# A change to a kernel

A Trainium2 kernel in raw Bass. Each change is traced through the code before it is run; then its result is given, and at the end why.

## The inputs

From the reference program:

~~~python
kernel_name = 'mk_decoder_postln_d4_seqx_r8_3918d8'
~~~

The reference program's inputs, by name, type and shape:

~~~text
x: float32 [8, 128, 256]
ctx_2048: float32 [8, 128, 256]
mask_BxS2_bk0: bool [8, 128]
L0_attn_w_qkv: float32 [3072, 256]
L0_attn_w_proj: float32 [256, 2048]
L0_xattn_Wq: float32 [512, 256]
L0_xattn_Wk: float32 [256, 64]
L0_xattn_Wv: float32 [256, 64]
L0_xattn_Wsk: float32 [256, 64]
L0_xattn_Wsv: float32 [256, 64]
L0_xattn_Wo: float32 [256, 256]
L0_ffn_weight: float32 [256, 256]
L0_ffn_lora_A: float32 [8, 16, 256]
L0_ffn_lora_B: float32 [8, 256, 16]
L0_ffn_router_w: float32 [8, 256]
L1_attn_Wq: float32 [256, 2048]
L1_attn_Wk: float32 [256, 2048]
L1_attn_Wv: float32 [256, 2048]
L1_attn_Wo: float32 [2048, 256]
L1_attn_lambda_init: float32 [16]
L1_xattn_gamma: float32 []
L1_ffn_gate_w: float32 [32, 256]
L1_ffn_Wg: float32 [32, 256, 96]
L1_ffn_Wu: float32 [32, 256, 96]
L1_ffn_Wd: float32 [32, 96, 256]
L1_ffn_cWg: float32 [16, 256, 128]
L1_ffn_cWu: float32 [16, 256, 128]
L1_ffn_cWd: float32 [16, 128, 256]
L2_attn_Wq: float32 [256, 256]
L2_attn_bq: float32 [256]
L2_attn_Wk: float32 [256, 256]
L2_attn_bk: float32 [256]
L2_attn_Wv: float32 [256, 256]
L2_attn_bv: float32 [256]
L2_attn_Wo: float32 [256, 256]
L2_attn_bo: float32 [256]
L2_xattn_w: float32 [256]
L2_xattn_u: float32 [256]
L2_ffn_Wg: float32 [16, 256]
L2_ffn_W1: float32 [16, 176, 256]
L2_ffn_W2: float32 [16, 256, 176]
L2_ffn_W3: float32 [16, 176, 256]
L2_ffn_W1s: float32 [352, 256]
L2_ffn_W2s: float32 [256, 352]
L2_ffn_W3s: float32 [352, 256]
L3_attn_in_proj_w: float32 [256, 1024]
L3_attn_conv_w: float32 [512, 1, 4]
L3_attn_conv_b: float32 [512]
L3_attn_x_proj_w: float32 [512, 160]
L3_attn_dt_proj_w: float32 [128, 512]
L3_attn_dt_proj_b: float32 [512]
L3_attn_out_proj_w: float32 [512, 256]
L3_attn_A_log: float32 [512, 16]
L3_attn_D_param: float32 [512]
L3_ffn_gate_w: float32 [8, 256]
L3_ffn_w1: float32 [8, 128, 256]
L3_ffn_w2: float32 [8, 256, 128]
L3_ffn_w3: float32 [8, 128, 256]
L3_ffn_sw1: float32 [128, 256]
L3_ffn_sw2: float32 [256, 128]
L3_ffn_sw3: float32 [128, 256]
~~~

## The kernel

This version passes the check below. Parts that the changes do not touch are left out, as marked.

~~~python
from collections import namedtuple
from contextlib import ExitStack
import numpy as np
import concourse.bass as bass
from concourse import mybir
F32 = mybir.dt.float32
F32R = mybir.dt.float32r
BF16 = mybir.dt.bfloat16
U16 = mybir.dt.uint16
I32 = mybir.dt.int32
U8 = mybir.dt.uint8
ALU = mybir.AluOpType
# ... lines 13 to 51 left out
LW, SW = 640, 768
def bits(a):
    return (np.ascontiguousarray(a, np.float32).view(np.uint32) >> 16).astype(np.uint16)
def constants():
# ... lines 56 to 96 left out
    for n, v in (("order", 128 * TILES + np.arange(4)), ("large", LW * ex), ("small", SW * (ex // 2)),
# ... lines 98 to 134 left out
    def wait_ge(self, sem, value):
        if value > self.seen.get(sem, 0):
            self.seen[sem] = value
            self.e.wait_ge(sem, value)
# ... lines 139 to 159 left out
def build(nc, A, out):
    with ExitStack() as ctx:
# ... lines 162 to 179 left out
        with nc.sbuf_tensor("WL", [128, 32 * LW], F32) as WL:
# ... lines 181 to 183 left out
        with nc.sbuf_tensor("AR1", [128, 12288], F32) as AR1:
            pass
        with nc.sbuf_tensor("R1", [128, 12288], F32R) as R1:
            pass
        with nc.sbuf_tensor("R2", [128, 7168], F32R) as R2:
            with nc.sbuf_tensor("AR2", [128, 5120], F32) as AR2:
# ... lines 190 to 224 left out
        s_rf, s_zero, s_large, s_late, s_scat = s_c, s_al, s_n, s_y, sem("s_scat")
        s_rot = sem("s_rot")
        s_xg, s_put, s_z = s_sh, [sem(f"s_put{i}") for i in range(2)], s_b + [sem(f"s_z{i}") for i in range(5)]
        xs = nc.dram_tensor("xs", (33 * REGION, ROW), F32).ap()
        zs = nc.dram_tensor("zs", (128 * TILES + 4096, 256), F32).ap()
# ... lines 230 to 353 left out
        class GroupedAttention:
            def __init__(self, l):
# ... lines 356 to 369 left out
                self.WH, self.WL = rounded.ring(2, 1280), rounded.ring(2, 1280)
# ... lines 371 to 407 left out
            def pe_job(self, e, job):
# ... lines 409 to 427 left out
                else:
# ... lines 429 to 433 left out
                    wh, wl = self.half(self.WH[g % 2], o, size), self.half(self.WL[g % 2], o, size)
# ... lines 435 to 606 left out
            def pool(self, e):
                T = self.T
                def split(g):
                    for src, o, part in self.parts(g):
# ... lines 611 to 614 left out
                        e.tt(self.half(self.WL[g % 2], o, n), src, self.half(self.WH[g % 2], o, n),
# ... lines 616 to 1107 left out
        class DifferenceAttention:
            SUMMED = 55
            def __init__(self, l):
# ... lines 1111 to 1125 left out
                self.WH, self.WL = rounded.take(1536), rounded.take(1536)
# ... lines 1127 to 1182 left out
            def pe_job(self, e, job):
# ... lines 1184 to 1192 left out
                elif job[0] == "v":
# ... lines 1194 to 1196 left out
                    wh, wl = self.part(self.WH, 2), self.part(self.WL, 2)
# ... lines 1198 to 1202 left out
                else:
# ... lines 1204 to 1207 left out
                    wh, wl = self.part(self.WH, i), self.part(self.WL, i)
# ... lines 1209 to 1390 left out
            def pool_split(self, e, g, i):
# ... lines 1392 to 1394 left out
                e.tt(self.part(self.WL, i), self.parts(g)[i], self.part(self.WH, i), ALU.subtract).then_inc(T.wl.sem, 1)
# ... lines 1396 to 1796 left out
        class Experts:
# ... lines 1798 to 1802 left out
            def __init__(self, l, units, free, turn, entries, scaled_in):
# ... lines 1804 to 1817 left out
                self.WH, self.WL = rounded.ring(4, 768), rounded.ring(4, 768)
# ... lines 1819 to 1870 left out
            def pe_into(self, e, i, what, o, free, done):
                T = self.T
                u, n = self.steps[i]
                wh, wl = self.WH[u % 4], self.WL[u % 4]
# ... lines 1875 to 1889 left out
            def pe_down(self, e, i):
                T = self.T
                u, n = self.steps[i]
                wh, wl = self.WH[u % 4][:, 512:768], self.WL[u % 4][:, 512:768]
# ... lines 1894 to 2074 left out
            def pool_split(self, e, u):
# ... lines 2076 to 2078 left out
                e.tt(self.WL[u % 4], self.weights(u), self.WH[u % 4], ALU.subtract).then_inc(T.wl.sem, 1)
# ... lines 2080 to 2084 left out
        class DispatchedExperts:
# ... lines 2086 to 2124 left out
            def sp_constants(self, e):
                e.e.dma_start(self.rf, A["rf"]).then_inc(s_rf, 16)
                e.e.dma_start(self.rb.bitcast(U16), A["rb"]).then_inc(s_rf, 16)
            def sp_zero(self, e, regions):
                for x in regions:
                    e.e.dma_start(xs[REGION * x:REGION * (x + 1), :], A["zero"]).then_inc(s_zero, 16)
# ... lines 2131 to 2138 left out
            def sp(self, e):
                T = self.T
                for k, o in ((9, 0), (7, 4096), (8, 8192)):
                    e.wait_ge(*released[k])
                    e.e.dma_start(WL[:, o:o + 4096], A["gl"][:, o:o + 4096]).then_inc(s_large, 16)
                e.wait_ge(*N[3].added.at(8))
                e.e.dma_start(AR1[:, :], A["gs"]).then_inc(s_large, 16)
                e.wait_ge(*T.tabled.at(1))
                for i in range(TILES):
                    self.sp_load(e, i)
                    if i == 8:
                        layers[6].sp_weights(e)
                for i in range(2):
                    e.wait_ge(s_put[i], 16 * ((TILES + 1 - i) // 2))
                for b in range(8):
                    e.e.dma_start(self.G[b], zs[128 * TILES + 512 * b:128 * TILES + 512 * (b + 1), :].rearrange("(p j) n -> p (j n)", j=4)).then_inc(s_z[b], 16)
            def pe_logits(self, e, b):
                e.wait_ge(s_c, 48)
                need_xt(e, self.l, b)
                if b >= 5:
                    e.wait_ge(*layers[4].T.exped.at(64))
                e.mm(self.place(b), XT[:, 0, tok(b)], self.router[:, 0:32], True, False)
                e.mm(self.place(b), XT[:, 1, tok(b)], self.router[:, 32:64], False, True).then_inc(self.T.logits.sem, 1)
            def pe_rank(self, e, b):
                T = self.T
                e.wait_ge(s_rf, 48 + 32)
                e.wait_ge(*T.chosen.at(b + 1))
                e.mm(self.place(b), self.rbc("tri"), self.mk[:, b], True, False)
                if b == 1:
                    e.mm(self.place(b), self.rbc("ones"), self.mk[:, 0], False, False)
                if b > 1:
                    e.wait_ge(*T.counted.at(b - 1))
                    e.mm(self.place(b), self.rbc("ones"), self.macc[b % 2], False, False)
                e.mm(self.place(b), self.rbc("ones"), self.rbc("region"), False, True).then_inc(T.ranked.sem, 1)
            def pe_need_bank(self, e, b):
                e.wait_ge(*self.T.slots.at(min(b, 5)))
            def pe_totals(self, e):
                T = self.T
                e.wait_ge(*T.counted.at(7))
                e.mm(banks[0][:, 0:32], self.rbc("ones"), self.macc[0], True, True).then_inc(T.totals.sem, 1)
            def pe_starts(self, e):
                e.wait_ge(*self.T.widened.at(1))
                tp(e, banks[1][:, 0:TILES], self.wide[0:TILES, :]).then_inc(self.T.startsup.sem, 1)
            def pe_offsets(self, i):
                why = "offsets are made of an expert's number"
                _, at = nc.values_load_multi_w_load_instructions(
                    self.tab[i:i + 1, 0:2], engines=[mybir.EngineType.PE], min_val=0, max_val=31 * LW,
                    skip_runtime_bounds_check_because=why)
                return at[0], nc.s_assert_within(at[1], 0, 15 * SW, skip_runtime_bounds_check_because=why)
            def pe_turn_x(self, e, i):
                T = self.T
                e.wait_ge(s_xg[i % 3], 16 * (i // 3 + 1))
                e.wait_ge(*T.xcopied.at(i - 1))
                o = banks[6][:, 256 * (i % 2):256 * (i % 2 + 1)]
                tp(e, o[:, 0:128], self.xg[i % 3][:, 0:128])
                tp(e, o[:, 128:256], self.xg[i % 3][:, 128:256]).then_inc(T.xupright.sem, 1)
            def gates(self, i):
                return banks[2 + i % 2][:, 0:448].rearrange("p (t n) -> p t n", t=2)
            def pe_gate(self, e, i, at):
                T, x, o = self.T, self.xt[i % 2], self.gates(i)
                e.wait_ge(*T.xcopied.at(i + 1))
                e.wait_ge(*T.prod.at(i - 1))
                for c in range(2):
                    e.mm(o[:, :, 0:96], x[:, tok(c)], WL[:, bass.ds(at[0] + 192 * c, 192)], c == 0, c == 1)
                for c in range(2):
                    t = e.mm(o[:, :, 96:224], x[:, tok(c)], AR1[:, bass.ds(at[1] + 256 * c, 256)], c == 0, c == 1)
                t.then_inc(T.gate.sem, 1)
            def pe_turn_a(self, e, i):
                T, a = self.T, self.a[i % 2]
                e.wait_ge(*T.prod.at(i + 1))
                e.wait_ge(*T.acopied.at(i))
                o = banks[4][:, 256 * (i % 2):256 * (i % 2 + 1)]
                tp(e, o[0:96, 0:128], a[:, 0:96])
                tp(e, o[:, 128:256], a[:, 96:224]).then_inc(T.aturned.sem, 1)
            def pe_down(self, e, i, at):
                T = self.T
                e.wait_ge(*T.acopied.at(i + 1))
                e.wait_ge(*T.ycopied.at(i))
                o = banks[5][:, 256 * (i % 2):256 * (i % 2 + 1)]
                e.mm(o, self.aL[i % 2][0:96, :], WL[0:96, bass.ds(at[0] + 384, 256)], True, False)
                e.mm(o, self.aS[i % 2], AR1[:, bass.ds(at[1] + 512, 256)], False, True).then_inc(T.down.sem, 1)
            def pe(self, e):
                T = self.T
                self.pe_rank(e, 7)
                self.pe_totals(e)
                e.wait_ge(s_large, 16 + 64)
                e.wait_ge(*T.tabled.at(1))
                self.pe_starts(e)
                at = {0: self.pe_offsets(0)}
                self.pe_turn_x(e, 0)
                for s in range(TILES + 1):
                    if s == LATE:
                        e.wait_ge(s_late, 32 + 16)
                    if s >= 1:
                        self.pe_turn_a(e, s - 1)
                    if s < TILES:
                        self.pe_gate(e, s, at[s])
                    if s + 1 < TILES:
                        at[s + 1] = self.pe_offsets(s + 1)
                        self.pe_turn_x(e, s + 1)
                    if s >= 1:
                        self.pe_down(e, s - 1, at.pop(s - 1))
                for b in range(4):
                    pe_turn_state(e, self.l, b)
            def dve_keep(self, e, b):
                T = self.T
                e.wait_ge(*T.logits.at(b + 1))
                e.e.tensor_copy(self.lg[:, b], self.place(b)).then_inc(T.kept.sem, 1)
            def dve_choose(self, e, b):
                T = self.T
                if b == 0:
                    e.wait_ge(s_rf, 48 + 32)
                    e.e.memset(self.pad[:, 32:40], -BIG).then_inc(e.sem, e.up())
                    e.e.memset(self.cut, -BIG).then_inc(e.sem, e.up())
                    e.e.tensor_copy(XX[:, :, 264:265], self.rfc("tag").unsqueeze(2)).then_inc(e.sem, e.up())
                e.wait_ge(*T.kept.at(b + 1))
                e.ts(self.pad[:, 0:32], self.lg[:, b], CLAMP, ALU.min).then_inc(e.sem, e.up())
                e.settle()
                e.e.max(self.best, self.pad[:, 0:32]).then_inc(e.sem, e.up())
                e.settle()
                e.e.tensor_copy(self.cut[:, 0:4], self.best[:, 0:4]).then_inc(e.sem, e.up())
                e.settle()
                e.e.match_replace(self.pad, self.cut, self.pad, BIG).then_inc(e.sem, e.up())
                e.settle()
                e.ts(self.mk[:, b], self.pad[:, 0:32], BIG, ALU.is_equal).then_inc(T.chosen.sem, 1)
                if b > 0:
                    e.wait_ge(*T.chosen.at(b + 1))
                    e.wait_ge(*T.ranked.at(b))
                    e.wait_ge(*T.counted.at(b - 1))
                    e.tt(self.macc[(b + 1) % 2], self.mk[:, 0] if b == 1 else self.macc[b % 2], self.mk[:, b],
                         ALU.add).then_inc(T.counted.sem, 1)
            def dve_slots(self, e, b):
                T = self.T
                e.wait_ge(*T.ranked.at(b + 1))
                e.tt(self.mS[:, b], self.place(b), self.mk[:, b], ALU.mult).then_inc(e.sem, e.up())
                e.settle()
                e.e.max(XX[:, b, 256:264], self.mS[:, b]).then_inc(e.sem, e.up())
                e.settle()
                e.ts(self.rows[:, b], self.ids(b), -1.0, ALU.add).then_inc(T.slots.sem, 1)
            def dve_table(self, e):
                T = self.T
                e.e.memset(self.edge[:, 0:1], 0.0).then_inc(e.sem, e.up())
                e.wait_ge(*T.totals.at(1))
                e.ts(self.n, banks[0][:, 0:32], 127.0, ALU.add).then_inc(e.sem, e.up())
                e.settle()
                e.ts(self.n, self.n, 7, ALU.logical_shift_right).then_inc(e.sem, e.up())
                e.settle()
                e.ts(self.t, self.n, 1.0, ALU.max).then_inc(e.sem, e.up())
                e.settle()
                e.scan(self.edge[:, 1:33], self.t, self.t, 0.0, ALU.add, ALU.max).then_inc(e.sem, e.up())
                e.settle()
                e.ts(self.below, self.edge, self.rfc("place"), ALU.is_le).then_inc(e.sem, e.up())
                e.st3(self.back, self.edge[:, 0:32], -128.0, self.rfc("region"), ALU.mult, ALU.add).then_inc(e.sem, e.up())
                e.settle()
                e.tt(self.hit, self.below[:, 0:32], self.below[:, 1:33], ALU.subtract).then_inc(e.sem, e.up())
                e.settle()
                p = self.prod.rearrange("p (x e) -> p x e", x=3)
                e.tt(p[:, 0], self.hit, self.rfc("large"), ALU.mult).then_inc(e.sem, e.up())
                e.tt(p[:, 1], self.hit, self.rfc("small"), ALU.mult).then_inc(e.sem, e.up())
                e.st3(p[:, 2], self.back, self.rfc("row"), self.hit, ALU.add, ALU.mult).then_inc(e.sem, e.up())
                e.settle()
                e.red(self.offsets, p, ALU.add).then_inc(e.sem, e.up())
                e.settle()
                e.tt(self.tab, self.offsets, self.rfc("spare"), ALU.add).then_inc(T.tabled.sem, 1)
                e.ts(self.wide, self.offsets[:, 2:3].broadcast_to([128, 128]), 32.0 * REGION, ALU.add).then_inc(T.widened.sem, 1)
            def dve_own(self, e):
                e.wait_ge(*self.T.startsup.at(1))
                e.ts(self.own, banks[1][:, 0:TILES], self.rfc("own"), ALU.add).then_inc(self.T.owned.sem, 1)
            def over(self, v, n):
                return v.unsqueeze(2).broadcast_to([128, 8, n])
            def dve_less(self, e):
                T = self.T
                e.wait_ge(*T.kept.at(8))
                e.red(self.m, self.lg, ALU.max).then_inc(e.sem, e.up())
                e.settle()
                e.tt(self.ex, self.lg, self.over(self.m, 32), ALU.subtract).then_inc(T.lessmax.sem, 1)
# ... lines 2315 to 2344 left out
                e.wait_ge(*T.aturned.at(i + 1))
                e.wait_ge(*T.down.at(i - 1))
                e.e.tensor_copy(self.aL[i % 2][0:96, :], o[0:96, 0:128])
                e.e.tensor_copy(self.aS[i % 2], o[:, 128:256]).then_inc(T.acopied.sem, 1)
            def dve_prod(self, e, i):
                T, g, a, u = self.T, self.sg[i % 2], self.a[i % 2], self.gates(i)[:, 1]
                e.wait_ge(*T.silued.at(i + 1))
                e.wait_ge(*T.aturned.at(i - 1))
                e.tt(a[:, 0:96], g[:, 0:96], u[:, 0:96], ALU.mult)
                e.st3(a[:, 96:224], g[:, 96:224], 0.05, u[:, 96:224], ALU.mult, ALU.mult).then_inc(T.prod.sem, 1)
            def dve_same(self, e, i):
                e.wait_ge(*self.T.owned.at(1))
                e.wait_ge(s_xg[i % 3], 16 * (i // 3 + 1))
                e.ts(self.same[i % 3], self.xg[i % 3][:, 256:260], self.own[:, i:i + 1], ALU.is_equal).then_inc(e.sem, e.up())
            def dve_direct(self, e, i):
                e.settle()
                e.st3(self.same[i % 3], self.rfc("order"), self.xg[i % 3][:, 264:265], self.same[i % 3], ALU.add,
                      ALU.mult).then_inc(e.sem, e.up())
            def dve_dest(self, e, i):
                T = self.T
                e.settle()
                if i >= 3:
                    e.wait_ge(s_put[(i - 3) % 2], 16 * ((i - 3) // 2 + 1))
                e.red(self.to, self.same[i % 3], ALU.max).then_inc(e.sem, e.up())
                e.settle()
                e.ts(self.dest[i % 3], self.rfc("place"), 128.0 * i, ALU.add, self.to, ALU.max).then_inc(T.directed.sem, 1)
            def dve_combine(self, e, b):
                T, l, y, G = self.T, self.l, Y[:, b, :], self.G[b].rearrange("p (j n) -> p j n", j=4)
                e.wait_ge(*T.shares.at(1))
                e.wait_ge(s_z[b], (96 if b < 3 else 0) + 16)
                need_x(e, l, b)
                for j in range(4):
                    t = e.st3(y, G[:, j, :], self.share[:, b, j:j + 1], y if j else X[:, b, :], ALU.mult, ALU.add)
                    if j < 3:
                        t.then_inc(e.sem, e.up())
                        e.settle()
                t.then_inc(N[l].added.sem, 1)
                e.wait_ge(*N[l].added.at(b + 1))
                e.e.bn_stats(stt[:, b, :], y).then_inc(e.sem, e.up())
                e.settle()
                e.e.bn_aggr(mv[:, b, :], stt[:, b, :]).then_inc(N[l].aggr.sem, 1)
            def dve(self, e):
                self.dve_keep(e, 7)
                self.dve_choose(e, 7)
                self.dve_slots(e, 7)
                self.dve_table(e)
                self.dve_less(e)
                self.dve_own(e)
                for s in range(TILES + 1):
                    if s < TILES:
                        self.dve_same(e, s)
                    if s >= 1:
                        self.dve_copy_a(e, s - 1)
                    if s < TILES:
                        self.dve_direct(e, s)
                        self.dve_prod(e, s)
                        self.dve_dest(e, s)
                    if 4 <= s < 11:
                        self.dve_shares(e, s - 4)
                for b in range(4):
                    self.dve_combine(e, b)
                    if b:
                        dve_norm(e, self.l, b - 1)
                dve_norm(e, self.l, 3)
            def act_copy_x(self, e, i):
                T = self.T
                e.wait_ge(*T.xupright.at(i + 1))
                e.wait_ge(*T.gate.at(i - 1))
                e.e.copy(self.xt[i % 2], banks[6][:, 256 * (i % 2):256 * (i % 2 + 1)]).then_inc(T.xcopied.sem, 1)
            def act_silu(self, e, i):
                T = self.T
                e.wait_ge(*T.gate.at(i + 1))
                e.wait_ge(*T.prod.at(i - 1))
                e.act(self.sg[i % 2], self.gates(i)[:, 0], ACT.Silu).then_inc(T.silued.sem, 1)
            def act_copy_y(self, e, i):
                T = self.T
                e.wait_ge(*T.down.at(i + 1))
                if i >= 2:
                    e.wait_ge(s_put[i % 2], 16 * (i // 2))
                e.e.copy(self.yg[i % 2], banks[5][:, 256 * (i % 2):256 * (i % 2 + 1)]).then_inc(T.ycopied.sem, 1)
            def act(self, e):
                T, l = self.T, self.l
                e.wait_ge(*N[l - 1].added.at(8))
                e.e.dma_start(WL[:, 12288:32 * LW], A["gl"][:, 12288:32 * LW]).then_inc(s_late, 16)
                e.wait_ge(*T.lessmax.at(1))
                e.act(self.ex, self.ex, ACT.Exp).then_inc(T.lexped.sem, 1)
                self.act_copy_x(e, 0)
                for s in range(TILES + 1):
                    if s < TILES:
                        self.act_silu(e, s)
                    if s + 1 < TILES:
                        self.act_copy_x(e, s + 1)
                    if s >= 1:
                        self.act_copy_y(e, s - 1)
                for b in range(4):
                    act_copy_state(e, l, b)
            def pool_scatter(self, e, b):
                T = self.T
                if b == 0:
                    e.wait_ge(s_zero, 16 + 16 * 33)
                need_x(e, self.l, b)
                e.wait_ge(*T.slots.at(b + 1))
                for j in range(4):
                    e.e.indirect_dma_start(xs[:, :], bass.IndirectOffsetOnAxis(ap=self.rows[:, b, j:j + 1], axis=0),
                                           XX[:, b, :], None).then_inc(s_scat, 16)
            def pool_put(self, e, i):
                T = self.T
                e.wait_ge(*T.directed.at(i + 1))
                e.wait_ge(*T.ycopied.at(i + 1))
                e.e.indirect_dma_start(zs[:, :], bass.IndirectOffsetOnAxis(ap=self.dest[i % 3], axis=0), self.yg[i % 2],
                                       None).then_inc(s_put[i % 2], 16)
            def pool(self, e):
                self.pool_scatter(e, 7)
                for i in range(TILES):
                    self.pool_put(e, i)
                for b in range(4):
                    pool_rstd(e, self.l, b)
        class SharedAndFourExperts(Experts):
            BEGUN = 1
            FRONTED = 1
            def __init__(self, l):
                super().__init__(l, [22, 23, 24, 20, 21] + list(range(20)), 3, 4, 17, False)
                self.R = Routing(l, self.room, 16, 4, banks[2])
                self.router = smc("r2")
            @staticmethod
            def rows(u):
                return side_by_side(u, 176) if u < 22 else [(16, 0, 128)]
            def dve_route(self, e, j):
                T, R = self.T, self.R
                if j == 20:
                    layers[10].dve_mask(e)
                if j == 0:
                    R.dve_logits(e, T.logits)
                    R.dve_less_max(e, T.lessmax)
                    R.dve_top(e, R.lg)
                    self.dve_front(e, 0)
                    e.settle()
                    e.wait_ge(*T.lexped.at(1))
                    R.dve_share(e, R.s)
                    e.e.memset(self.c3[:, :, 16:17], 1.0).then_inc(e.sem, e.up())
                    e.settle()
                    e.tt(self.c3[:, :, 0:16], R.ex, R.mk, ALU.mult).then_inc(T.shares.sem, 1)
            def act_route(self, e, j):
                if j == 0:
                    self.R.act_exp(e, self.T.lessmax, self.T.lexped)
            def pool(self, e):
                e.wait_ge(*self.T.shares.at(1))
                self.pool_split(e, 2)
                super().pool(e)
        class SharedAndTwoExperts(Experts):
            BEGUN = 1
            def __init__(self, l):
                super().__init__(l, [8, 5, 6, 7, 0, 1, 2, 3, 4], 1, 1, 9, True)
                self.R = Routing(l, self.room, 8, 2)
                self.clamped = self.room.take(64).rearrange("p (b e) -> p b e", b=8)
                self.router = smc("r3")
            @staticmethod
            def rows(u):
                return [(u, 0, 128)]
            def dve_route(self, e, j):
                T, R = self.T, self.R
                if j == 0:
                    R.dve_logits(e, T.logits)
                    e.ts(self.clamped, R.lg, CLAMP, ALU.min).then_inc(T.lessmax.sem, 1)
                    e.wait_ge(*T.lessmax.at(1))
                    R.dve_top(e, self.clamped)
                    e.wait_ge(*T.lexped.at(1))
                    e.ts(R.ex, R.ex, 1.0, ALU.add).then_inc(e.sem, e.up())
                    e.settle()
                    e.e.reciprocal(R.ex, R.ex).then_inc(e.sem, e.up())
                    e.e.memset(self.c3[:, :, 8:9], 1.0).then_inc(e.sem, e.up())
                    e.settle()
                    e.tt(self.c3[:, :, 0:8], R.ex, R.mk, ALU.mult).then_inc(T.shares.sem, 1)
            def act_route(self, e, j):
                T = self.T
                if j == 0:
                    e.wait_ge(*T.lessmax.at(1))
                    e.act(self.R.ex, self.R.lg, ACT.Exp, scale=-1.0).then_inc(T.lexped.sem, 1)
            def pool(self, e):
                e.wait_ge(*self.T.shares.at(1))
                self.pool_split(e, 2)
                super().pool(e)
        class RotaryAttention:
            def __init__(self, l, after):
                self.l, self.after = l, after
                room, early = after.room, after.early
                self.wq = [CR[:, 512 + 1024 * i:1536 + 1024 * i].bitcast(F32) for i in range(4)]
                self.wq += [CR[:, 7168 + 1024 * i:8192 + 1024 * i].bitcast(F32) for i in range(2)]
                self.ws = [w.rearrange("p (c n) -> p c n", c=2) for w in self.wq]
                self.tmp = early.ring(4, 512)
                self.q3 = early.take(2048).rearrange("p (c n) -> p c n", c=2)
                self.k3 = room.take(2048).rearrange("p (c n) -> p c n", c=2)
                self.v4 = room.take(8 * 16 * 17).rearrange("p (b h e) -> p b h e", b=8, h=16)
                self.KB = room.ring(4, 1024)
# ... lines 2539 to 2543 left out
            def sp_weights(self, e):
                e.wait_ge(*N[self.l - 2].added.at(8))
                for i, w in enumerate(self.wq):
                    e.e.dma_start(w, A["wrot"][:, 512 * i:512 * (i + 1)]).then_inc(s_rot, 16)
# ... lines 2548 to 3652 left out
        with nc.Block() as block:
            @block.sync
            def _(raw):
                e = Engine(raw, s_own["sp"])
                def weights(k):
                    if k >= 3:
                        e.wait_ge(*released[k - 3])
                    e.e.dma_start(chunk(k), A["wts"][starts[k]:starts[k] + 128 * sizes[k]].rearrange("(p n) -> p n", p=128)).then_inc(s_w[k % 3], 16)
# ... lines 3661 to 3664 left out
                e.e.dma_start(XT[:, :, :], A["xT"]).then_inc(s_x, 16)
                weights(0)
                e.e.dma_start(cb[:, :].bitcast(U16), A["cb"]).then_inc(s_c, 16)
                e.e.dma_start(sm[:, :], A["small"]).then_inc(s_c, 16)
                e.e.dma_start(cf[:, :], A["cf"]).then_inc(s_c, 16)
                e.e.dma_start(X[:, :, :], A["xN"]).then_inc(s_n, 16)
                e.e.dma_start(CX[:, :, :], A["cN"]).then_inc(s_y, 16)
                e.e.dma_start(CT[:, :, :], A["cT"]).then_inc(s_y, 16)
                e.e.dma_start(alibi, A["alibi"]).then_inc(s_al, 16)
# ... lines 3674 to 3679 left out
                e.e.dma_start(layers[10].m8, A["mask"].partition_broadcast(128)).then_inc(s_m, 16)
# ... lines 3681 to 3690 left out
                e.e.dma_start(CR[:, 5120:7168].bitcast(U16), A["sel"][:, 5120:7168]).then_inc(s_sel, 16)
# ... lines 3692 to 3727 left out
def pack(inputs):
    I = {k: np.asarray(v) for k, v in inputs.items()}
# ... lines 3730 to 3761 left out
    gl = np.concatenate([expert(I["L1_ffn_Wg"][i], I["L1_ffn_Wu"][i], I["L1_ffn_Wd"][i]) for i in range(32)], 1)
# ... lines 3763 to 3812 left out
    return {"wts": wts, "small": small, "cf": cf, "cb": cb, "alibi": al.reshape(128, 8, 512), "sel": sel, "xN": xN,
            "xT": xT, "cN": cN, "cT": cT, "rf": rf, "rb": rb, "gl": gl, "gs": gs, "wrot": wrot,
            "zero": np.zeros((REGION, ROW), np.float32),
            "mask": np.ascontiguousarray(I["mask_BxS2_bk0"]).reshape(1024)}
def kernel(**inputs):
# ... lines 3818 to 3820 left out
    arrays, A = {}, {}
    for name, a in pack(inputs).items():
        arrays[f"in_{name}"] = a
        A[name] = nc.dram_tensor(f"in_{name}", a.shape, mybir.dt.from_np(a.dtype), kind="ExternalInput").ap()
    out = nc.dram_tensor("out_0", (8, 128, 256), F32, kind="ExternalOutput").ap()
    build(nc, A, out)
    r = _run(nc, [arrays], core_ids=[0])
    return r.results[0]["out_0"]
~~~

## The check

Each version is built for the chip and then run in the instruction-level simulator with its race detector on. The run must end, and the outputs must be finite and agree with the reference within bounds. A version can fail by a data race, a semaphore race, a deadlock, NaN or inf, wrong values, a read of memory that it has not written, or a refusal by the build. The simulator fills memory that was never written with NaN and refuses most reads of bytes that still belong to an earlier tile.

## Change 1, to the kernel above

~~~diff
--- before.py
+++ after.py
@@ -2452,7 +2452,7 @@
                 e.wait_ge(*T.directed.at(i + 1))
                 e.wait_ge(*T.ycopied.at(i + 1))
                 e.e.indirect_dma_start(zs[:, :], bass.IndirectOffsetOnAxis(ap=self.dest[i % 3], axis=0), self.yg[i % 2],
-                                       None).then_inc(s_put[i % 2], 16)
+                                       None, compute_op=ALU.add).then_inc(s_put[i % 2], 16)
             def pool(self, e):
                 self.pool_scatter(e, 7)
                 for i in range(TILES):
~~~

### Trace

1. The diff has one hunk, in `pool_put`. The indirect DMA from `self.yg[i % 2]` into `zs[:, :]`, rows picked by `self.dest[i % 3]`, gains `compute_op=ALU.add`. Semaphores `s_put[i % 2]`, the +16 increment, shapes and indices are unchanged. The DRAM tensor `zs`, of `128 * TILES + 4096` rows by 256 F32, changes from written to read, added to and written.

2. Legality of the operand. The instruction is issued on the Pool queue by `e.e.indirect_dma_start`. The Trainium skill, on DMA, ties per-element accumulation to SWDGE, that is, to GpSimd, and speaks of indirect scatter with accumulate-add, so the engine suits. Both `zs` and the output tile of the ScalarE copy appear to be 256 columns wide; `zs` is F32, while the declaration of `yg` is left out. Whether the builder names this argument `compute_op` for an indirect DMA cannot be read off the printed code, but the form is plausible. No refusal follows from the printed lines.

3. Who writes `zs` before the first put? The declaration is `zs = nc.dram_tensor("zs", (128 * TILES + 4096, 256), F32).ap()`, with no `kind="ExternalInput"`, so no host data fills it. The printed zeroing is `sp_zero`: `e.e.dma_start(xs[REGION * x:REGION * (x + 1), :], A["zero"])`. It covers `xs`, not `zs`. `A["zero"]` is `np.zeros((REGION, ROW), np.float32)`, shaped for `xs` rows of `ROW` columns. The wait `16 + 16 * 33` in `pool_scatter` accounts for 33 regions of `xs` plus one earlier increment, and `xs` has `33 * REGION` rows; nothing is left in that count for `zs`.

4. Could a left-out line fill `zs`? The semaphores for `zs` are `s_put` and `s_z`. `s_put[b]` counts puts only: `e.wait_ge(s_put[i], 16 * ((TILES + 1 - i) // 2))` equals 16 times the number of puts of parity i. `s_z[b]` counts loads of `self.G[b]` out of `zs`. In the version with a plain copy every row that `sp` reads, `zs[128 * TILES : 128 * TILES + 4096]`, is produced by a put, so no initial fill was needed. No printed line or count shows one.

5. First trip, i = 0. `dve_dest` forms `e.ts(self.dest[i % 3], self.rfc("place"), 128.0 * i, ALU.add, self.to, ALU.max)`. For a slot holding a real token, `self.to` is the maximum of `(order + tag) * same`, with `order` starting at `128 * TILES`, so the row lies in the upper 4096 rows. For a spare slot `to` is 0 and the destination is `place + 0`, a private dump row below `128 * TILES`. With the change, the 128 rows named are read first. None has been written by any earlier instruction: put 0 is the first access.

6. What do those reads give? The check states that memory never written is filled with NaN. Then NaN + y = NaN is written back to each row. Alternatively the simulator flags the read of unwritten memory itself. The check lists both failures; which one is reported depends on whether DRAM scratch reads inside a DMA accumulate are caught at the read or through the NaN value. DRAM scratch that is allocated but not written is filled, not owned by an earlier tile, so the rule that refuses outright (bytes of an earlier tile) does not apply here; the NaN arises as a value.

7. Middle trip, i = 5: `s_put[1]` gets its third increment. Destinations are unique across tiles, since dump rows carry `128.0 * i` and token rows carry token and choice, so no row receives two additions. Is there a new race between puts? The Trainium skill warns that an accumulate holds nothing between its read and its write. Puts i and i+1 can be in flight together, as `act_copy_y` waits for put i-2 only. Disjoint rows close this in fact; a race detector that treats an indirect access as the whole of `zs` would already have seen two unordered overlapping writes with plain copies. A detector that treats the accumulate's read differently is not ruled out by the printed lines.

8. Last trip, i = TILES - 1. `sp` waits for all puts before loading `G[b]`, so that order stands. `dve_combine` then computes `e.st3(y, G[:, j, :], self.share[:, b, j:j + 1], y if j else X[:, b, :], ALU.mult, ALU.add)`. A NaN in any `G` element goes into `Y`, then `bn_stats`, and later layers to the output. No step in between masks it.

9. Waits and counts are unchanged, so neither deadlock nor a semaphore race is introduced. The certain fault is that the addition's initial value is undefined on every schedule. NaN on the way ranks first; the same fault reported as a read of unwritten memory ranks second, a race from the added reads third. The forecast is failure by NaN.

Verdict before the run: it produces NaN or inf (chance of passing: 4 in 100).

### Result

The version produced NaN or inf.

~~~text
NonfiniteError: zs has 131072 nan elements, 100%
~~~

## Trying a fix

Steps 3 to 6 and 8 found this fault. The 131072 elements are the 512 rows by 256 columns of `zs` that one load of `self.G[b]` reads; 100% of them became NaN because the added `compute_op=ALU.add` has no written initial value.

~~~diff
--- before.py
+++ after.py
@@ -228,4 +228,5 @@
         xs = nc.dram_tensor("xs", (33 * REGION, ROW), F32).ap()
         zs = nc.dram_tensor("zs", (128 * TILES + 4096, 256), F32).ap()
+        zs_fills = [(r, min(512, 128 * TILES + 4096 - r)) for r in range(0, 128 * TILES + 4096, 512)]
         sq = nc.dram_tensor("sq", (2, 2, 16, 8, 3, 512), F32).ap()
         shd = nc.dram_tensor("shd", (48, 1024), F32).ap()
@@ -2145,4 +2146,7 @@
                 e.e.dma_start(AR1[:, :], A["gs"]).then_inc(s_large, 16)
                 e.wait_ge(*T.tabled.at(1))
+                e.wait_ge(s_zero, 16 + 16 * 33)
+                for r, n in zs_fills:
+                    e.e.dma_start(zs[r:r + n, :], A["zero"][0:n, 0:256]).then_inc(s_zero, 16)
                 for i in range(TILES):
                     self.sp_load(e, i)
@@ -2450,4 +2454,6 @@
             def pool_put(self, e, i):
                 T = self.T
+                if i == 0:
+                    e.wait_ge(s_zero, 16 + 16 * 33 + 16 * len(zs_fills))
                 e.wait_ge(*T.directed.at(i + 1))
                 e.wait_ge(*T.ycopied.at(i + 1))
~~~

Every row of `zs`, dump rows included, is zero before put 0, so each addition gives the copied value. SP waits for the 16 + 16 * 33 increments that the scatter's wait counts before it adds more, which keeps that wait sound. Left-out lines could still hold a later use of `s_al`, a `REGION` below 512 rows, or a rule on accumulating puts. These are unlikely, since a region likely holds all 1024 tokens. Chance of passing: 86 in 100.

The patched version passed the check.

The pass confirms that a zero fill finished before put 0 ends the NaN; no chip ran the patched version. The patch cures the fault and keeps the accumulate. The first put now waits for every fill, and the dump rows are filled though no printed line loads them; only the accumulate reads them. That no left-out line uses `s_al` later, and that `REGION` is at least 512, were guesses that this run did not upset. No run tested the SP wait alone.

## Why change 1 failed

The Trainium skill, on DMA, says that an accumulating DMA reads its destination and writes it later. The result is therefore the initial value plus the addend, and the initial value must have been written first. A plain put overwrites its rows without reading them, which protected the kernel before the change.

A chip would be harmed too (not run): no printed line of the failing version gives the rows an initial value, so each put would add to whatever HBM held, finite or not.

The trace in hindsight. Steps 3 and 6 decided it, and they hold. The failing run settles step 2's doubt, since the build accepted the operand, and step 6's alternative, since the report is of NaN values. The size reported fits a `G[b]` load, so that run likely stopped before the arithmetic of step 8. Step 7's possible race was not reported, and the patched version, which keeps the accumulating puts, passed with the race detector on. Step 4 rested on printed counts for code partly left out, and step 5's private spare rows on the unprinted values of `place`. Step 4 is also not exact in saying that `s_z[b]` counts loads of `self.G[b]`: `s_z` begins with the reused `s_b`, and `dve_combine` allows for 96 earlier counts where `b < 3`. This does not touch the cause.

To carry over. When a scatter into a scratch DRAM tensor is changed from a copy to an accumulate, look for the instruction that gives each destination row that is read later the right initial value (zero, if the result of the copy is to be kept), and for the wait that orders it before the first put that adds to that row. A zeroing of a different tensor, here `xs`, does not count.
